# A change to a kernel

A Trainium2 kernel in Tile for eight cores. Each change is traced through the code before it is run; then its result is given, and at the end why.

## The inputs

From the reference program:

~~~python
kernel_name = 'mk_adj_resnorm_d4_adj_512_bc7d25'
~~~

The reference program's inputs, by name, type and shape, before any split over the cores:

~~~text
x: bfloat16 [128, 128, 512]
adj: bfloat16 [128, 128, 128]
L0_gnn_kernel: bfloat16 [512, 512]
L0_gnn_bias: bfloat16 [512]
L1_gnn_W_qk: bfloat16 [128, 512]
L1_gnn_W_v: bfloat16 [512, 512]
L2_gnn_W: bfloat16 [512, 1024]
L3_gnn_W: bfloat16 [512, 512]
L3_gnn_b: bfloat16 [512]
~~~

## The kernel

This version passes the check below.

~~~python
from concourse import bass, mybir
from concourse.libnrt import PhysicalAddress, get_dma_mask_from_physical, logical_to_physical_core_id
from concourse.masks import make_identity
BF = mybir.dt.bfloat16
F32 = mybir.dt.float32
ALU = mybir.AluOpType
ACTF = mybir.ActivationFunctionType
X = mybir.AxisListType.X
NB = 16
G = 2
N = 128
D = 512
C = D // 128
def input_shard_spec():
    every = ("core_a", "core_b", "hbm")
    return {"x": (every, None, None), "adj": (every, None, None)}
def kernel(tc, ins, outs):
    nc = tc.nc
    x, adj = ins["x"], ins["adj"]
    out = outs[0]
    groups = NB // G
    import contextlib
    with contextlib.ExitStack() as ctx:
        const = ctx.enter_context(tc.tile_pool(name="const", bufs=1))
        big = ctx.enter_context(tc.tile_pool(name="big", bufs=1))
        raw = ctx.enter_context(tc.tile_pool(name="raw", bufs=1))
        work = ctx.enter_context(tc.tile_pool(name="work", bufs=2))
        psum = ctx.enter_context(tc.psum_pool(name="psum", bufs=2))
        ident = const.tile([128, 128], BF, name="ident")
        make_identity(nc, ident[:])
        identf = const.tile([128, 128], F32, name="identf")
        nc.vector.tensor_copy(identf[:], ident[:])
        nhalf = const.tile([128, G], F32, name="nhalf")
        nc.vector.memset(nhalf[:], -0.5)
        onescol = const.tile([128, 1], BF, name="onescol")
        nc.vector.memset(onescol[:], 1.0)
        sel0 = const.tile([128, 128], BF, name="sel0")
        nc.vector.memset(sel0[:], 0.0)
        nc.vector.memset(sel0[0:1, :], 1.0)
        b0 = const.tile([128, D], BF, name="b0")
        nc.vector.memset(b0[:], 0.0)
        adj_t = [big.tile([128, G, 128], BF, name=f"adj{g}") for g in range(groups)]
        x_t = [big.tile([128, G, D], BF, name=f"x{g}") for g in range(groups)]
        k0 = const.tile([128, C, D], BF, name="k0")
        w3 = const.tile([128, C, D], BF, name="w3")
        wv_raw = raw.tile([128, C, D], BF, name="wv_raw")
        w2_raw = raw.tile([128, C, 2 * D], BF, name="w2_raw")
        wqk_raw = raw.tile([128, D], BF, name="wqk_raw")
        b3 = const.tile([128, D], BF, name="b3")
        def load_adj(g, eng):
            eng.dma_start(out=adj_t[g][:], in_=adj[g * G:(g + 1) * G].rearrange("b n m -> n b m"))
        def load_x(g, eng):
            eng.dma_start(out=x_t[g][:], in_=x[g * G:(g + 1) * G].rearrange("b n f -> n b f"))
        load_adj(0, nc.sync)
        nc.scalar.dma_start(out=wqk_raw[:], in_=ins["L1_gnn_W_qk"][:, :])
        load_x(0, nc.sync)
        nc.scalar.dma_start(out=wv_raw[:], in_=ins["L1_gnn_W_v"].rearrange("(c p) d -> p c d", p=128))
        nc.sync.dma_start(out=k0[:], in_=ins["L0_gnn_kernel"].rearrange("(c p) o -> p c o", p=128))
        nc.scalar.dma_start(out=b0[0:1, :], in_=ins["L0_gnn_bias"][:].unsqueeze(0))
        load_adj(1, nc.scalar)
        load_x(1, nc.sync)
        nc.sync.dma_start(out=w2_raw[:], in_=ins["L2_gnn_W"].rearrange("(c p) d -> p c d", p=128))
        load_adj(2, nc.sync)
        load_x(2, nc.sync)
        nc.sync.dma_start(out=b3[:], in_=ins["L3_gnn_b"][:].unsqueeze(0).broadcast_to([128, D]))
        nc.sync.dma_start(out=w3[:], in_=ins["L3_gnn_W"].rearrange("(c p) o -> p c o", p=128))
        for g in range(3, groups):
            load_adj(g, nc.sync)
            load_x(g, nc.sync)
        wvT = const.tile([128, C, D], BF, name="wvT")
        wqkT = const.tile([128, C, 128], BF, name="wqkT")
        w2T = const.tile([128, 2 * C, D], BF, name="w2T")
        flip = [0]
        def evac(dst, src):
            flip[0] ^= 1
            if flip[0]:
                nc.vector.tensor_copy(dst, src)
            else:
                nc.scalar.copy(dst, src)
        def weight_T(dst, src_of):
            p = psum.tile([128, C, 128], BF, tag="tp", name="wt_ps")
            for j in range(C):
                nc.tensor.transpose(p[:, j, :], src_of(j), ident[:])
            evac(dst, p[:])
        def weights_l1():
            weight_T(wqkT[:], lambda j: wqk_raw[:, j * 128:(j + 1) * 128])
            for c in range(C):
                weight_T(wvT[:, c, :].rearrange("p (j e) -> p j e", j=C),
                         lambda j: wv_raw[:, j, c * 128:(c + 1) * 128])
        def weights_l2():
            for c in range(2 * C):
                weight_T(w2T[:, c, :].rearrange("p (j e) -> p j e", j=C),
                         lambda j: w2_raw[:, j, c * 128:(c + 1) * 128])
        anT = [big.tile([128, G, 128], BF, name=f"anT{g}") for g in range(groups)]
        ajT = [big.tile([128, G, 128], BF, name=f"ajT{g}") for g in range(groups)]
        degc = [big.tile([128, G], F32, name=f"degc{g}") for g in range(groups)]
        rs = [big.tile([128, G], F32, name=f"rs{g}") for g in range(groups)]
        def bc(ap):
            return ap.unsqueeze(2).broadcast_to([128, G, 128])
        def rsqrt(dst, src, scale, bias):
            n = src.shape[1]
            t = work.tile([128, G], F32, tag="lg", bufs=4, name="lg")
            nc.gpsimd.tensor_scalar(t[:, 0:n], src, scale, bias, ALU.mult, ALU.add)
            nc.gpsimd.tensor_tensor(dst, t[:, 0:n], nhalf[:, 0:n], ALU.pow)
        pre = {}
        def prep(g):
            a = adj_t[g]
            eng = nc.vector if g == 0 else nc.gpsimd
            deg = work.tile([128, G], F32, name="deg")
            nc.vector.tensor_reduce(out=deg[:], in_=a[:], axis=X, op=ALU.add)
            dh = work.tile([128, G], F32, name="dh")
            rsqrt(dh[:], deg[:], 1.0, 1.0)
            dg = work.tile([128, G], F32, name="dg")
            nc.vector.tensor_scalar(dg[:], deg[:], 1e-6, None, ALU.max)
            nc.vector.tensor_scalar(degc[g][:], dg[:], 0.125, None, ALU.mult)
            rdeg = work.tile([128, G], F32, name="rdeg")
            nc.vector.reciprocal(rdeg[:], dg[:])
            ah = work.tile([128, G, 128], BF, name="ah")
            eng.tensor_tensor(ah[:], a[:], ident[:].unsqueeze(1).broadcast_to([128, G, 128]), ALU.add)
            ahd = work.tile([128, G, 128], BF, name="ahd")
            eng.tensor_tensor(ahd[:], ah[:], bc(dh[:]), ALU.mult)
            ajn = work.tile([128, G, 128], BF, name="ajn")
            eng.tensor_tensor(ajn[:], a[:], bc(rdeg[:]), ALU.mult)
            pre[g] = ahd, ajn, dh
        def prep_an(g):
            ahd, _, dh = pre[g]
            p = psum.tile([128, G, 128], BF, tag="tp", name="an_ps")
            for j in range(G):
                nc.tensor.transpose(p[:, j, :], ahd[:, j, :], ident[:])
            nc.vector.tensor_tensor(anT[g][:], p[:], bc(dh[:]), ALU.mult)
        def prep_aj(g):
            _, ajn, _ = pre[g]
            p2 = psum.tile([128, G, 128], BF, tag="tp", name="aj_ps")
            for j in range(G):
                nc.tensor.transpose(p2[:, j, :], ajn[:, j, :], ident[:])
            nc.scalar.copy(ajT[g][:], p2[:])
        def prep_rs(g):
            p3 = psum.tile([128, G], F32, tag="sm", name="rs_ps")
            for j in range(G):
                nc.tensor.matmul(p3[:, j:j + 1], lhsT=anT[g][:, j, :], rhs=onescol[:], start=True, stop=True)
            nc.vector.tensor_copy(rs[g][:], p3[:])
        class LN:
            def __init__(self, name):
                self.h = work.tile([128, G, D], BF, tag="h", bufs=6, name="h")
                self.sum = work.tile([128, G], F32, tag="sum", bufs=7, name="sum")
                self.nm = work.tile([128, G], F32, tag="nm", bufs=7, name="nm")
                self.ssq = work.tile([128, G], F32, tag="ssq", bufs=7, name="ssq")
                self.rstd = work.tile([128, G], F32, tag="rstd", bufs=7, name="rstd")
            def residual(self, j, in0, scalar, op0, in1):
                nc.vector.scalar_tensor_tensor(self.h[:, j, :], in0, scalar, in1, op0, ALU.add,
                                               accum_out=self.sum[:, j:j + 1])
            def finish(self, dst_of, per=G, after=None):
                for k in range(0, G, per):
                    sl = slice(k, k + per)
                    nc.vector.tensor_scalar(self.nm[:, sl], self.sum[:, sl], -1.0 / D, None, ALU.mult)
                    for j in range(k, k + per):
                        junk = work.tile([128, D], BF, tag="junk", bufs=2, name="junk")
                        nc.scalar.activation(junk[:], self.h[:, j, :], ACTF.Square, bias=self.nm[:, j:j + 1],
                                             accum_out=self.ssq[:, j:j + 1])
                    rsqrt(self.rstd[:, sl], self.ssq[:, sl], 1.0 / D, 1e-5)
                    for j in range(k, k + per):
                        nc.vector.tensor_scalar(dst_of(j), self.h[:, j, :], self.nm[:, j:j + 1],
                                                self.rstd[:, j:j + 1], ALU.add, ALU.mult)
                    if after is not None:
                        after(k, per)
        cur = {g: x_t[g] for g in range(groups)}
        def new_x():
            return work.tile([128, G, D], BF, tag="xn", bufs=9, name="xn")
        def agg_T(xj, aT, on_act):
            p = psum.tile([128, C, 128], F32, tag="ag", name="ag_ps")
            for c in range(C):
                nc.tensor.matmul(p[:, c, :], lhsT=xj[:, c * 128:(c + 1) * 128], rhs=aT, start=True, stop=True)
            s = work.tile([128, C, 128], BF, tag="agT", bufs=3, name="agT")
            (nc.scalar.copy if on_act else nc.vector.tensor_copy)(s[:], p[:])
            return s
        def x_T(xj, tag, bufs):
            p = psum.tile([128, C, 128], BF, tag="tp", name="xT_ps")
            for c in range(C):
                nc.tensor.transpose(p[:, c, :], xj[:, c * 128:(c + 1) * 128], ident[:])
            s = work.tile([128, C, 128], BF, tag=tag, bufs=bufs, name="xT")
            nc.vector.tensor_copy(s[:], p[:])
            return s
        lns, lhs, xT1, qks, wgs, wsm, ens = {}, {}, {}, {}, {}, {}, {}
        def norm(key, g):
            xn = new_x()
            lns.pop((key, g)).finish(lambda j: xn[:, j, :])
            cur[g] = xn
        def l0a(g, j):
            lhs[0, g, j] = agg_T(cur[g][:, j, :], anT[g][:, j, :], True)
        def l0b(g, j):
            if j == 0:
                lns[0, g] = LN("l0")
            a = lhs.pop((0, g, j))
            p = psum.tile([128, D], F32, tag="po", name="po")
            for c in range(C):
                nc.tensor.matmul(p[:], lhsT=a[:, c, :], rhs=k0[:, c, :], start=(c == 0), stop=False)
            nc.tensor.matmul(p[:], lhsT=sel0[:], rhs=b0[:], start=False, stop=True)
            lns[0, g].residual(j, p[:], 0.0, ALU.max, cur[g][:, j, :])
            if j == G - 1:
                norm(0, g)
        def l1t(g, j):
            xT1[g, j] = x_T(cur[g][:, j, :], "xT1", 5)
        def l1q(g, j):
            t = xT1[g, j]
            p = psum.tile([128, 128], F32, tag="sm", name="qk_ps")
            for c in range(C):
                nc.tensor.matmul(p[:], lhsT=t[:, c, :], rhs=wqkT[:, c, :], start=(c == 0), stop=(c == C - 1))
            qk = work.tile([128, 128], BF, tag="qk", bufs=4, name="qk")
            nc.scalar.copy(qk[:], p[:])
            qks[g, j] = qk
        def l1k(g, j):
            if j == 0:
                wgs[g] = work.tile([128, G], F32, tag="wg", bufs=2, name="wg")
            qk = qks.pop((g, j))
            p2 = psum.tile([128, 64], F32, tag="sm", name="ak_ps")
            nc.tensor.matmul(p2[:], lhsT=ajT[g][:, j, :], rhs=qk[:, 64:128], start=True, stop=True)
            jk = work.tile([128, 64], F32, tag="jk", bufs=2, name="jk")
            nc.vector.scalar_tensor_tensor(jk[:], p2[:], degc[g][:, j:j + 1], qk[:, 0:64], ALU.mult, ALU.mult,
                                           accum_out=wgs[g][:, j:j + 1])
        def l1s(g):
            pT = psum.tile([G, 128], F32, tag="sm", name="pT")
            nc.tensor.matmul(pT[:], lhsT=wgs[g][:], rhs=identf[:], start=True, stop=True)
            nmx = work.tile([G, 1], F32, tag="nmx", name="nmx")
            nc.vector.tensor_reduce(out=nmx[:], in_=pT[:], axis=X, op=ALU.max, negate=True)
            e = work.tile([G, 128], F32, tag="e", name="e")
            es = work.tile([G, 1], F32, tag="es", name="es")
            nc.scalar.activation(e[:], pT[:], ACTF.Exp, bias=nmx[:], accum_out=es[:])
            er = work.tile([G, 1], F32, tag="er", name="er")
            nc.vector.reciprocal(er[:], es[:])
            en = work.tile([G, 128], F32, tag="en", name="en")
            nc.vector.tensor_scalar(en[:], e[:], er[:], None, ALU.mult)
            ens[g] = en
        def l1w(g):
            pw = psum.tile([128, G], F32, tag="sm", name="pw")
            nc.tensor.matmul(pw[:], lhsT=ens.pop(g)[:], rhs=identf[0:G, 0:G], start=True, stop=True)
            w = work.tile([128, G], F32, tag="wsm", bufs=3, name="wsm")
            nc.vector.tensor_copy(w[:], pw[:])
            wsm[g] = w
        def l1v(g, j):
            if j == 0:
                lns[1, g] = LN("l1")
            t = xT1.pop((g, j))
            p = psum.tile([128, D], F32, tag="po", name="po")
            for c in range(C):
                nc.tensor.matmul(p[:], lhsT=t[:, c, :], rhs=wvT[:, c, :], start=(c == 0), stop=(c == C - 1))
            lns[1, g].residual(j, p[:], wsm[g][:, j:j + 1], ALU.mult, cur[g][:, j, :])
            if j == G - 1:
                norm(1, g)
        def l2a(g, j):
            xj = cur[g][:, j, :]
            lhs[2, g, j] = x_T(xj, "xT2", 3), agg_T(xj, ajT[g][:, j, :], True)
        def l2b(g, j):
            if j == 0:
                lns[2, g] = LN("l2")
            t, a = lhs.pop((2, g, j))
            p = psum.tile([128, D], F32, tag="po", name="po")
            for c in range(C):
                nc.tensor.matmul(p[:], lhsT=t[:, c, :], rhs=w2T[:, c, :], start=(c == 0), stop=False)
            for c in range(C):
                nc.tensor.matmul(p[:], lhsT=a[:, c, :], rhs=w2T[:, C + c, :], start=False, stop=(c == C - 1))
            lns[2, g].residual(j, p[:], 0.0, ALU.max, cur[g][:, j, :])
            if j == G - 1:
                norm(2, g)
        def l3a(g, j):
            xj = cur[g][:, j, :]
            rb = work.tile([128, D], BF, tag="rb", bufs=2, name="rb")
            nc.gpsimd.tensor_scalar(rb[:], b3[:], rs[g][:, j:j + 1], 0.0, ALU.mult, ALU.add)
            xb = work.tile([128, D], BF, tag="xb", bufs=2, name="xb")
            nc.gpsimd.tensor_tensor(xb[:], rb[:], xj, ALU.add)
            lhs[3, g, j] = agg_T(xj, anT[g][:, j, :], True), xb
        def l3b(g, j):
            if j == 0:
                lns[3, g] = LN("l3")
            a, xb = lhs.pop((3, g, j))
            p = psum.tile([128, D], F32, tag="po", name="po")
            for c in range(C):
                nc.tensor.matmul(p[:], lhsT=a[:, c, :], rhs=w3[:, c, :], start=(c == 0), stop=(c == C - 1))
            lns[3, g].residual(j, p[:], 1.0, ALU.mult, xb[:])
            if j == G - 1:
                y = yout[g]
                lns.pop((3, g)).finish(lambda j: y[:, j, :], per=1 if g == groups - 1 else G,
                                       after=lambda k, per: ship(g, k, per))
        yout = x_t
        dram = ctx.enter_context(tc.tile_pool(name="dram", bufs=1, space=bass.MemoryType.DRAM))
        in_dram = 4
        land = [dram.tile([7, G, N, D], BF, name=f"land{g}") if g < in_dram else
                big.tile([128, 7, G, D], BF, name=f"land{g}") for g in range(groups)]
        cc = ctx.enter_context(tc.collective(replica_groups=[list(range(8))],
                                             shared_outs=[t[:] for t in land], sems=groups + 1))
        def phys_of(logical, pa):
            return logical_to_physical_core_id(logical % 128, pa.node_id, trn_type="TRN2")
        def ship(g, k, per):
            recv = cc.sems[g + (k > 0)]
            sl = slice(k, k + per)
            b0_ = g * G + k
            for arm in tc.SwitchCoreId([mybir.EngineType.Pool, mybir.EngineType.SP], n=512):
                rank = arm.logical % 8
                root = arm.logical - rank
                pa = arm.pa
                tgt = phys_of(root, pa)
                if rank:
                    dst = (land[g][rank - 1, sl].rearrange("b n f -> n b f") if g < in_dram
                           else land[g][:, rank - 1, sl])
                    cc.remote_dma(dst, yout[g][:, sl], remote_sem=recv, pid=tgt % 8, routing_id=pa.rid,
                                  dma_engine_mask=get_dma_mask_from_physical(pa.phys, tgt))
                else:
                    cc.wait_entry_barrier(synchronizes=[land[g][:]])
                    nc.sync.dma_start(out=out[b0_:b0_ + per].rearrange("b n f -> n b f"), in_=yout[g][:, sl])
                    total = sum(bin(get_dma_mask_from_physical(phys_of(root + r, pa), pa.phys)).count("1")
                                for r in range(1, 8))
                    got = land[g][:, sl] if g < in_dram else land[g][:, :, sl]
                    cc.wait_inc(recv, total, acquire=[got])
                    for r in range(1, 8):
                        b = r * NB + b0_
                        if g < in_dram:
                            nc.sync.dma_start(out=out[b:b + per], in_=land[g][r - 1, sl])
                        else:
                            nc.sync.dma_start(out=out[b:b + per].rearrange("b n f -> n b f"),
                                              in_=land[g][:, r - 1, sl])
        heavy = []
        ok = lambda g: 0 <= g < groups
        for t in range(groups + 3):
            a, b, c, d = t, t - 1, t - 2, t - 3
            lead = []
            if ok(b):
                lead = [[(l1t, b, 0), (l1t, b, 1)], [(l1q, b, 0), (l1q, b, 1)], [(l1k, b, 0), (l1k, b, 1)], [(l1s, b)]]
            slot = []
            if ok(a):
                slot += [((l0b, a, j), (l0a, a, j)) for j in range(G)]
            if ok(c):
                slot += [((l2b, c, j), (l2a, c, j)) for j in range(G)]
            nv = len(slot)
            if ok(b):
                slot += [((l1v, b, j), None) for j in range(G)]
            if ok(d):
                slot += [((l3b, d, j), (l3a, d, j)) for j in range(G)]
            now = [[] for _ in slot]
            for i, items in enumerate(lead):
                now[min(i, nv)] += items
            if ok(b):
                now[nv] += [(l1w, b)]
            if ok(t + 1):
                now[-1] += [(prep_an, t + 1), (prep_aj, t + 1), (prep_rs, t + 1)]
            if t == 1:
                now[1] += [(weights_l2,)]
            heavy += [(h, l, n) for (h, l), n in zip(slot, now)]
        def run(item):
            item[0](*item[1:])
        with tc.manual_schedule(engines={mybir.EngineType.PE}):
            prep(0)
            weights_l1()
            prep_an(0)
            prep_aj(0)
            prep_rs(0)
            prep(1)
            run(heavy[0][1])
            for i, (h, _, now) in enumerate(heavy):
                if h[0] is l0b and h[2] == 0 and ok(h[1] + 2):
                    prep(h[1] + 2)
                for item in now:
                    run(item)
                if i + 1 < len(heavy) and heavy[i + 1][1] is not None:
                    run(heavy[i + 1][1])
                run(h)
~~~

## The check

Each version is built for the chip and then run in the instruction-level simulator with its race detector on. The run must end, and the outputs must be finite and agree with the reference within bounds. A version can fail by a data race, a semaphore race, a deadlock, NaN or inf, wrong values, a read of memory that it has not written, or a refusal by the build. The simulator fills memory that was never written with NaN and refuses most reads of bytes that still belong to an earlier tile. Tile gives a tile its slot at its first write; tiles of one tag take their slots in the order in which the code first writes them, while other ready work may be reordered; a deadlock over slots is found when the kernel is built.

## Change 1, to the kernel above

~~~diff
--- before.py
+++ after.py
@@ -34,11 +34,7 @@
         nc.vector.memset(nhalf[:], -0.5)
         onescol = const.tile([128, 1], BF, name="onescol")
         nc.vector.memset(onescol[:], 1.0)
-        sel0 = const.tile([128, 128], BF, name="sel0")
-        nc.vector.memset(sel0[:], 0.0)
-        nc.vector.memset(sel0[0:1, :], 1.0)
         b0 = const.tile([128, D], BF, name="b0")
-        nc.vector.memset(b0[:], 0.0)
         adj_t = [big.tile([128, G, 128], BF, name=f"adj{g}") for g in range(groups)]
         x_t = [big.tile([128, G, D], BF, name=f"x{g}") for g in range(groups)]
         k0 = const.tile([128, C, D], BF, name="k0")
@@ -52,19 +48,21 @@
         def load_x(g, eng):
             eng.dma_start(out=x_t[g][:], in_=x[g * G:(g + 1) * G].rearrange("b n f -> n b f"))
         load_adj(0, nc.sync)
-        nc.scalar.dma_start(out=wqk_raw[:], in_=ins["L1_gnn_W_qk"][:, :])
-        load_x(0, nc.sync)
-        nc.scalar.dma_start(out=wv_raw[:], in_=ins["L1_gnn_W_v"].rearrange("(c p) d -> p c d", p=128))
+        load_x(0, nc.scalar)
         nc.sync.dma_start(out=k0[:], in_=ins["L0_gnn_kernel"].rearrange("(c p) o -> p c o", p=128))
-        nc.scalar.dma_start(out=b0[0:1, :], in_=ins["L0_gnn_bias"][:].unsqueeze(0))
-        load_adj(1, nc.scalar)
+        nc.scalar.dma_start(out=b0[:], in_=ins["L0_gnn_bias"][:].unsqueeze(0).broadcast_to([128, D]))
+        load_adj(1, nc.sync)
+        nc.sync.dma_start(out=wqk_raw[:], in_=ins["L1_gnn_W_qk"][:, :])
         load_x(1, nc.sync)
-        nc.sync.dma_start(out=w2_raw[:], in_=ins["L2_gnn_W"].rearrange("(c p) d -> p c d", p=128))
+        nc.sync.dma_start(out=wv_raw[:], in_=ins["L1_gnn_W_v"].rearrange("(c p) d -> p c d", p=128))
         load_adj(2, nc.sync)
         load_x(2, nc.sync)
+        nc.sync.dma_start(out=w2_raw[:], in_=ins["L2_gnn_W"].rearrange("(c p) d -> p c d", p=128))
+        load_adj(3, nc.sync)
+        load_x(3, nc.sync)
         nc.sync.dma_start(out=b3[:], in_=ins["L3_gnn_b"][:].unsqueeze(0).broadcast_to([128, D]))
         nc.sync.dma_start(out=w3[:], in_=ins["L3_gnn_W"].rearrange("(c p) o -> p c o", p=128))
-        for g in range(3, groups):
+        for g in range(4, groups):
             load_adj(g, nc.sync)
             load_x(g, nc.sync)
         wvT = const.tile([128, C, D], BF, name="wvT")
@@ -82,15 +80,14 @@
             for j in range(C):
                 nc.tensor.transpose(p[:, j, :], src_of(j), ident[:])
             evac(dst, p[:])
-        def weights_l1():
+        def t_wqk():
             weight_T(wqkT[:], lambda j: wqk_raw[:, j * 128:(j + 1) * 128])
-            for c in range(C):
-                weight_T(wvT[:, c, :].rearrange("p (j e) -> p j e", j=C),
-                         lambda j: wv_raw[:, j, c * 128:(c + 1) * 128])
-        def weights_l2():
-            for c in range(2 * C):
-                weight_T(w2T[:, c, :].rearrange("p (j e) -> p j e", j=C),
-                         lambda j: w2_raw[:, j, c * 128:(c + 1) * 128])
+        def t_wv(c):
+            weight_T(wvT[:, c, :].rearrange("p (j e) -> p j e", j=C),
+                     lambda j: wv_raw[:, j, c * 128:(c + 1) * 128])
+        def t_w2(c):
+            weight_T(w2T[:, c, :].rearrange("p (j e) -> p j e", j=C),
+                     lambda j: w2_raw[:, j, c * 128:(c + 1) * 128])
         anT = [big.tile([128, G, 128], BF, name=f"anT{g}") for g in range(groups)]
         ajT = [big.tile([128, G, 128], BF, name=f"ajT{g}") for g in range(groups)]
         degc = [big.tile([128, G], F32, name=f"degc{g}") for g in range(groups)]
@@ -135,7 +132,7 @@
                 nc.tensor.transpose(p2[:, j, :], ajn[:, j, :], ident[:])
             nc.scalar.copy(ajT[g][:], p2[:])
         def prep_rs(g):
-            p3 = psum.tile([128, G], F32, tag="sm", name="rs_ps")
+            p3 = psum.tile([128, G], F32, tag="sm", bufs=1, name="rs_ps")
             for j in range(G):
                 nc.tensor.matmul(p3[:, j:j + 1], lhsT=anT[g][:, j, :], rhs=onescol[:], start=True, stop=True)
             nc.vector.tensor_copy(rs[g][:], p3[:])
@@ -149,23 +146,20 @@
             def residual(self, j, in0, scalar, op0, in1):
                 nc.vector.scalar_tensor_tensor(self.h[:, j, :], in0, scalar, in1, op0, ALU.add,
                                                accum_out=self.sum[:, j:j + 1])
-            def finish(self, dst_of, per=G, after=None):
-                for k in range(0, G, per):
-                    sl = slice(k, k + per)
-                    nc.vector.tensor_scalar(self.nm[:, sl], self.sum[:, sl], -1.0 / D, None, ALU.mult)
-                    for j in range(k, k + per):
-                        junk = work.tile([128, D], BF, tag="junk", bufs=2, name="junk")
-                        nc.scalar.activation(junk[:], self.h[:, j, :], ACTF.Square, bias=self.nm[:, j:j + 1],
-                                             accum_out=self.ssq[:, j:j + 1])
-                    rsqrt(self.rstd[:, sl], self.ssq[:, sl], 1.0 / D, 1e-5)
-                    for j in range(k, k + per):
-                        nc.vector.tensor_scalar(dst_of(j), self.h[:, j, :], self.nm[:, j:j + 1],
-                                                self.rstd[:, j:j + 1], ALU.add, ALU.mult)
-                    if after is not None:
-                        after(k, per)
+            def finish(self, dst_of, k, per):
+                sl = slice(k, k + per)
+                nc.vector.tensor_scalar(self.nm[:, sl], self.sum[:, sl], -1.0 / D, None, ALU.mult)
+                for j in range(k, k + per):
+                    junk = work.tile([128, D], BF, tag="junk", bufs=2, name="junk")
+                    nc.scalar.activation(junk[:], self.h[:, j, :], ACTF.Square, bias=self.nm[:, j:j + 1],
+                                         accum_out=self.ssq[:, j:j + 1])
+                rsqrt(self.rstd[:, sl], self.ssq[:, sl], 1.0 / D, 1e-5)
+                for j in range(k, k + per):
+                    nc.vector.tensor_scalar(dst_of(j), self.h[:, j, :], self.nm[:, j:j + 1],
+                                            self.rstd[:, j:j + 1], ALU.add, ALU.mult)
         cur = {g: x_t[g] for g in range(groups)}
         def new_x():
-            return work.tile([128, G, D], BF, tag="xn", bufs=9, name="xn")
+            return work.tile([128, G, D], BF, tag="xn", bufs=11, name="xn")
         def agg_T(xj, aT, on_act):
             p = psum.tile([128, C, 128], F32, tag="ag", name="ag_ps")
             for c in range(C):
@@ -180,45 +174,57 @@
             s = work.tile([128, C, 128], BF, tag=tag, bufs=bufs, name="xT")
             nc.vector.tensor_copy(s[:], p[:])
             return s
-        lns, lhs, xT1, qks, wgs, wsm, ens = {}, {}, {}, {}, {}, {}, {}
-        def norm(key, g):
-            xn = new_x()
-            lns.pop((key, g)).finish(lambda j: xn[:, j, :])
-            cur[g] = xn
+        lns, lhs, xT1, qks, wgs, wsm, ens, nxt = {}, {}, {}, {}, {}, {}, {}, {}
+        def norm(key, g, j):
+            per = per_of(g)
+            if j == 0:
+                nxt[g] = new_x()
+            if (j + 1) % per == 0:
+                xn = nxt[g]
+                lns[key, g].finish(lambda i: xn[:, i, :], j + 1 - per, per)
+            if j == G - 1:
+                cur[g] = nxt[g]
+        def per_of(g):
+            return 1 if g >= groups - 2 else G
+        def now_x(g, j):
+            return cur[g][:, j, :]
+        def bias_ps(b, scale):
+            p = psum.tile([128, D], F32, tag="po", bufs=3, name="po")
+            nc.scalar.activation(p[:], b[:], ACTF.Copy, scale=scale)
+            return p
         def l0a(g, j):
-            lhs[0, g, j] = agg_T(cur[g][:, j, :], anT[g][:, j, :], True)
+            lhs[0, g, j] = bias_ps(b0, 1.0), agg_T(cur[g][:, j, :], anT[g][:, j, :], True)
         def l0b(g, j):
             if j == 0:
                 lns[0, g] = LN("l0")
-            a = lhs.pop((0, g, j))
-            p = psum.tile([128, D], F32, tag="po", name="po")
-            for c in range(C):
-                nc.tensor.matmul(p[:], lhsT=a[:, c, :], rhs=k0[:, c, :], start=(c == 0), stop=False)
-            nc.tensor.matmul(p[:], lhsT=sel0[:], rhs=b0[:], start=False, stop=True)
+            p, a = lhs.pop((0, g, j))
+            for c in range(C):
+                nc.tensor.matmul(p[:], lhsT=a[:, c, :], rhs=k0[:, c, :], start=False, stop=(c == C - 1))
             lns[0, g].residual(j, p[:], 0.0, ALU.max, cur[g][:, j, :])
-            if j == G - 1:
-                norm(0, g)
+            norm(0, g, j)
         def l1t(g, j):
-            xT1[g, j] = x_T(cur[g][:, j, :], "xT1", 5)
-        def l1q(g, j):
-            t = xT1[g, j]
-            p = psum.tile([128, 128], F32, tag="sm", name="qk_ps")
-            for c in range(C):
-                nc.tensor.matmul(p[:], lhsT=t[:, c, :], rhs=wqkT[:, c, :], start=(c == 0), stop=(c == C - 1))
-            qk = work.tile([128, 128], BF, tag="qk", bufs=4, name="qk")
+            xT1[g, j] = x_T(cur[g][:, j, :], "xT1", 6)
+        def l1q(g):
+            p = psum.tile([128, G, 128], F32, tag="sm", bufs=1, name="qk_ps")
+            for j in range(G):
+                for c in range(C):
+                    nc.tensor.matmul(p[:, j, :], lhsT=xT1[g, j][:, c, :], rhs=wqkT[:, c, :],
+                                     start=(c == 0), stop=(c == C - 1))
+            qk = work.tile([128, G, 128], BF, tag="qk", bufs=3, name="qk")
             nc.scalar.copy(qk[:], p[:])
-            qks[g, j] = qk
-        def l1k(g, j):
-            if j == 0:
-                wgs[g] = work.tile([128, G], F32, tag="wg", bufs=2, name="wg")
-            qk = qks.pop((g, j))
-            p2 = psum.tile([128, 64], F32, tag="sm", name="ak_ps")
-            nc.tensor.matmul(p2[:], lhsT=ajT[g][:, j, :], rhs=qk[:, 64:128], start=True, stop=True)
-            jk = work.tile([128, 64], F32, tag="jk", bufs=2, name="jk")
-            nc.vector.scalar_tensor_tensor(jk[:], p2[:], degc[g][:, j:j + 1], qk[:, 0:64], ALU.mult, ALU.mult,
-                                           accum_out=wgs[g][:, j:j + 1])
+            qks[g] = qk
+        def l1k(g):
+            wgs[g] = work.tile([128, G], F32, tag="wg", bufs=2, name="wg")
+            qk = qks.pop(g)
+            p2 = psum.tile([128, G, 64], F32, tag="sm", bufs=1, name="ak_ps")
+            for j in range(G):
+                nc.tensor.matmul(p2[:, j, :], lhsT=ajT[g][:, j, :], rhs=qk[:, j, 64:128], start=True, stop=True)
+            for j in range(G):
+                jk = work.tile([128, 64], F32, tag="jk", bufs=2, name="jk")
+                nc.vector.scalar_tensor_tensor(jk[:], p2[:, j, :], degc[g][:, j:j + 1], qk[:, j, 0:64], ALU.mult,
+                                               ALU.mult, accum_out=wgs[g][:, j:j + 1])
         def l1s(g):
-            pT = psum.tile([G, 128], F32, tag="sm", name="pT")
+            pT = psum.tile([G, 128], F32, tag="sm", bufs=1, name="pT")
             nc.tensor.matmul(pT[:], lhsT=wgs[g][:], rhs=identf[:], start=True, stop=True)
             nmx = work.tile([G, 1], F32, tag="nmx", name="nmx")
             nc.vector.tensor_reduce(out=nmx[:], in_=pT[:], axis=X, op=ALU.max, negate=True)
@@ -231,7 +237,7 @@
             nc.vector.tensor_scalar(en[:], e[:], er[:], None, ALU.mult)
             ens[g] = en
         def l1w(g):
-            pw = psum.tile([128, G], F32, tag="sm", name="pw")
+            pw = psum.tile([128, G], F32, tag="sm", bufs=1, name="pw")
             nc.tensor.matmul(pw[:], lhsT=ens.pop(g)[:], rhs=identf[0:G, 0:G], start=True, stop=True)
             w = work.tile([128, G], F32, tag="wsm", bufs=3, name="wsm")
             nc.vector.tensor_copy(w[:], pw[:])
@@ -240,12 +246,11 @@
             if j == 0:
                 lns[1, g] = LN("l1")
             t = xT1.pop((g, j))
-            p = psum.tile([128, D], F32, tag="po", name="po")
+            p = psum.tile([128, D], F32, tag="po", bufs=3, name="po")
             for c in range(C):
                 nc.tensor.matmul(p[:], lhsT=t[:, c, :], rhs=wvT[:, c, :], start=(c == 0), stop=(c == C - 1))
             lns[1, g].residual(j, p[:], wsm[g][:, j:j + 1], ALU.mult, cur[g][:, j, :])
-            if j == G - 1:
-                norm(1, g)
+            norm(1, g, j)
         def l2a(g, j):
             xj = cur[g][:, j, :]
             lhs[2, g, j] = x_T(xj, "xT2", 3), agg_T(xj, ajT[g][:, j, :], True)
@@ -253,44 +258,40 @@
             if j == 0:
                 lns[2, g] = LN("l2")
             t, a = lhs.pop((2, g, j))
-            p = psum.tile([128, D], F32, tag="po", name="po")
+            p = psum.tile([128, D], F32, tag="po", bufs=3, name="po")
             for c in range(C):
                 nc.tensor.matmul(p[:], lhsT=t[:, c, :], rhs=w2T[:, c, :], start=(c == 0), stop=False)
             for c in range(C):
                 nc.tensor.matmul(p[:], lhsT=a[:, c, :], rhs=w2T[:, C + c, :], start=False, stop=(c == C - 1))
             lns[2, g].residual(j, p[:], 0.0, ALU.max, cur[g][:, j, :])
-            if j == G - 1:
-                norm(2, g)
+            norm(2, g, j)
         def l3a(g, j):
-            xj = cur[g][:, j, :]
-            rb = work.tile([128, D], BF, tag="rb", bufs=2, name="rb")
-            nc.gpsimd.tensor_scalar(rb[:], b3[:], rs[g][:, j:j + 1], 0.0, ALU.mult, ALU.add)
-            xb = work.tile([128, D], BF, tag="xb", bufs=2, name="xb")
-            nc.gpsimd.tensor_tensor(xb[:], rb[:], xj, ALU.add)
-            lhs[3, g, j] = agg_T(xj, anT[g][:, j, :], True), xb
+            lhs[3, g, j] = bias_ps(b3, rs[g][:, j:j + 1]), agg_T(cur[g][:, j, :], anT[g][:, j, :], True)
         def l3b(g, j):
             if j == 0:
                 lns[3, g] = LN("l3")
-            a, xb = lhs.pop((3, g, j))
-            p = psum.tile([128, D], F32, tag="po", name="po")
-            for c in range(C):
-                nc.tensor.matmul(p[:], lhsT=a[:, c, :], rhs=w3[:, c, :], start=(c == 0), stop=(c == C - 1))
-            lns[3, g].residual(j, p[:], 1.0, ALU.mult, xb[:])
-            if j == G - 1:
+            p, a = lhs.pop((3, g, j))
+            for c in range(C):
+                nc.tensor.matmul(p[:], lhsT=a[:, c, :], rhs=w3[:, c, :], start=False, stop=(c == C - 1))
+            lns[3, g].residual(j, p[:], 1.0, ALU.mult, cur[g][:, j, :])
+            per = per_of(g)
+            if (j + 1) % per == 0:
                 y = yout[g]
-                lns.pop((3, g)).finish(lambda j: y[:, j, :], per=1 if g == groups - 1 else G,
-                                       after=lambda k, per: ship(g, k, per))
+                lns[3, g].finish(lambda i: y[:, i, :], j + 1 - per, per)
+                ship(g, j + 1 - per, per)
         yout = x_t
         dram = ctx.enter_context(tc.tile_pool(name="dram", bufs=1, space=bass.MemoryType.DRAM))
+        units = [(g, k) for g in range(groups) for k in range(0, G, per_of(g))]
         in_dram = 4
-        land = [dram.tile([7, G, N, D], BF, name=f"land{g}") if g < in_dram else
-                big.tile([128, 7, G, D], BF, name=f"land{g}") for g in range(groups)]
+        land = [dram.tile([7, per_of(g), N, D], BF, name=f"land{g}_{k}") if u < in_dram else
+                big.tile([128, 7, per_of(g), D], BF, name=f"land{g}_{k}") for u, (g, k) in enumerate(units)]
         cc = ctx.enter_context(tc.collective(replica_groups=[list(range(8))],
-                                             shared_outs=[t[:] for t in land], sems=groups + 1))
+                                             shared_outs=[t[:] for t in land], sems=len(units)))
         def phys_of(logical, pa):
             return logical_to_physical_core_id(logical % 128, pa.node_id, trn_type="TRN2")
         def ship(g, k, per):
-            recv = cc.sems[g + (k > 0)]
+            u = units.index((g, k))
+            recv = cc.sems[u]
             sl = slice(k, k + per)
             b0_ = g * G + k
             for arm in tc.SwitchCoreId([mybir.EngineType.Pool, mybir.EngineType.SP], n=512):
@@ -299,66 +300,60 @@
                 pa = arm.pa
                 tgt = phys_of(root, pa)
                 if rank:
-                    dst = (land[g][rank - 1, sl].rearrange("b n f -> n b f") if g < in_dram
-                           else land[g][:, rank - 1, sl])
+                    dst = land[u][rank - 1].rearrange("b n f -> n b f") if u < in_dram else land[u][:, rank - 1]
                     cc.remote_dma(dst, yout[g][:, sl], remote_sem=recv, pid=tgt % 8, routing_id=pa.rid,
                                   dma_engine_mask=get_dma_mask_from_physical(pa.phys, tgt))
                 else:
-                    cc.wait_entry_barrier(synchronizes=[land[g][:]])
+                    cc.wait_entry_barrier(synchronizes=[land[u][:]])
                     nc.sync.dma_start(out=out[b0_:b0_ + per].rearrange("b n f -> n b f"), in_=yout[g][:, sl])
                     total = sum(bin(get_dma_mask_from_physical(phys_of(root + r, pa), pa.phys)).count("1")
                                 for r in range(1, 8))
-                    got = land[g][:, sl] if g < in_dram else land[g][:, :, sl]
-                    cc.wait_inc(recv, total, acquire=[got])
-                    for r in range(1, 8):
-                        b = r * NB + b0_
-                        if g < in_dram:
-                            nc.sync.dma_start(out=out[b:b + per], in_=land[g][r - 1, sl])
-                        else:
-                            nc.sync.dma_start(out=out[b:b + per].rearrange("b n f -> n b f"),
-                                              in_=land[g][:, r - 1, sl])
-        heavy = []
-        ok = lambda g: 0 <= g < groups
-        for t in range(groups + 3):
-            a, b, c, d = t, t - 1, t - 2, t - 3
-            lead = []
-            if ok(b):
-                lead = [[(l1t, b, 0), (l1t, b, 1)], [(l1q, b, 0), (l1q, b, 1)], [(l1k, b, 0), (l1k, b, 1)], [(l1s, b)]]
-            slot = []
-            if ok(a):
-                slot += [((l0b, a, j), (l0a, a, j)) for j in range(G)]
-            if ok(c):
-                slot += [((l2b, c, j), (l2a, c, j)) for j in range(G)]
-            nv = len(slot)
-            if ok(b):
-                slot += [((l1v, b, j), None) for j in range(G)]
-            if ok(d):
-                slot += [((l3b, d, j), (l3a, d, j)) for j in range(G)]
-            now = [[] for _ in slot]
-            for i, items in enumerate(lead):
-                now[min(i, nv)] += items
-            if ok(b):
-                now[nv] += [(l1w, b)]
-            if ok(t + 1):
-                now[-1] += [(prep_an, t + 1), (prep_aj, t + 1), (prep_rs, t + 1)]
-            if t == 1:
-                now[1] += [(weights_l2,)]
-            heavy += [(h, l, n) for (h, l), n in zip(slot, now)]
+                    cc.wait_inc(recv, total, acquire=[land[u][:]])
+                    rest = out.rearrange("(r q) n f -> r q n f", q=NB)[1:8, b0_:b0_ + per]
+                    if u < in_dram:
+                        nc.sync.dma_start(out=rest, in_=land[u][:])
+                    else:
+                        for i in range(per):
+                            nc.sync.dma_start(out=rest[:, i].rearrange("r n f -> n r f"), in_=land[u][:, :, i])
+        L0, V, L2, L3 = (l0a, l0b), (None, l1v), (l2a, l2b), (l3a, l3b)
+        order = [(L0, 0), (L0, 1), (L0, 2), (L0, 3), (V, 0), (L0, 4), (V, 1), (L2, 0),
+                 (L0, 5), (L2, 1), (V, 2), (L3, 0), (L0, 6), (L2, 2), (V, 3), (L3, 1),
+                 (L0, 7), (L2, 3), (V, 4), (L3, 2), (V, 5), (L2, 4), (L3, 3), (V, 6), (L2, 5), (L3, 4),
+                 (V, 7), (L2, 6), (L3, 5)]
+        heavy = [(kind, g, j) for kind, g in order for j in range(G)]
+        heavy += [(L3, 6, 0), (L2, 7, 0), (L2, 7, 1), (L3, 6, 1), (L3, 7, 0), (L3, 7, 1)]
+        light = [[] for _ in heavy]
+        def first(kind, g):
+            return heavy.index((kind, g, 0))
+        for g in range(groups):
+            v = first(V, g)
+            for back, items in ((5, [(l1t, g, 0), (l1t, g, 1)]), (4, [(l1q, g)]),
+                                (3, [(l1k, g)]), (2, [(l1s, g)]), (0, [(l1w, g)])):
+                light[v - back] += items
+            if g:
+                a = first(L0, g)
+                light[max(a - 2, 0)] += [(prep_an, g)]
+                light[a] += [(prep_aj, g)]
+                light[a + 1] += [(prep_rs, g)]
+                light[max(a - 8, 0)].insert(0, (prep, g))
+        for c in range(C):
+            light[c] += [(t_wv, c)]
+        light[0] += [(t_wqk,)]
+        for c in range(2 * C):
+            light[C + c] += [(t_w2, c)]
         def run(item):
             item[0](*item[1:])
         with tc.manual_schedule(engines={mybir.EngineType.PE}):
             prep(0)
-            weights_l1()
             prep_an(0)
+            l0a(0, 0)
             prep_aj(0)
             prep_rs(0)
-            prep(1)
-            run(heavy[0][1])
-            for i, (h, _, now) in enumerate(heavy):
-                if h[0] is l0b and h[2] == 0 and ok(h[1] + 2):
-                    prep(h[1] + 2)
-                for item in now:
+            for i, ((_, b), g, j) in enumerate(heavy):
+                for item in light[i]:
                     run(item)
-                if i + 1 < len(heavy) and heavy[i + 1][1] is not None:
-                    run(heavy[i + 1][1])
-                run(h)
+                if i + 1 < len(heavy):
+                    (a, _), g1, j1 = heavy[i + 1]
+                    if a is not None:
+                        a(g1, j1)
+                b(g, j)
~~~

### Trace

1. The diff, in order.
 - `sel0` and the `b0` memset go; `b0` is now filled by a broadcast DMA over all 128 partitions.
 - The load DMAs change order and queue.
 - `weights_l1` and `weights_l2` become `t_wqk`, `t_wv(c)` and `t_w2(c)` (PSUM tag `tp`).
 - Tag `sm` goes to one slot and tag `po` to three.
 - `finish` handles one span (k, per); `xn` goes from 9 to 11 bufs; `norm` takes j, with `nxt`.
 - `bias_ps` seeds a `po` bank by ScalarE; `l0b` and `l3b` run their matmuls with `start=False`. `rb` and `xb` go.
 - `l1q` and `l1k` handle both j in one `sm` tile; `qk` has 3 bufs and `xT1` has 6.
 - `land` becomes ten units, with one semaphore per unit; the output DMAs are merged.
 - The schedule is rebuilt as `order`, `heavy` and `light`, with `prep` placed through `insert(0, ...)`.

2. `b0`: `broadcast_to([128, D])` writes all 128 partitions, and `bias_ps(b0, 1.0)` reads them all. No unwritten byte is left by the lost memset. The reordered loads still write every tile that is read, and Tile orders each read after its DMA.

3. PSUM banks: `tp` 2, `ag` 2, `sm` 1, `po` 3, giving 8 of 8. `qk_ps` is 2 × 128 × 4 = 1024 bytes, within one bank. It fits exactly.

4. Does one `sm` slot block? `qk_ps`, `ak_ps`, `pT`, `pw` and `rs_ps` are each written and evacuated before the next in code order, and no evacuation needs a later `sm` tile. In `l1q` the j = 1 group's `start=True` clears written-bits in the bank, but group j = 0 is already finished and clearing leaves its data. This closes.

5. Seeded `po`: `nc.scalar.activation(p[:], b[:], ACTF.Copy, scale=scale)` writes fp32 into PSUM, which ScalarE may do. The matmuls then run with `start=False`. The Trainium skill's PSUM page states that ScalarE writes leave the bits alone and that such a matmul adds where the bit is set and overwrites where it is clear. Once any matmul has written all 512 columns, the bits are set on every partition. For the first use of each of the three banks, the result depends on the initial bits: the page says all set after `nrt_init`, and otherwise as the last kernel left them. In a fresh process the seed survives; the simulator's initial state is not printed. This stays a possible value fault, not a certain one.

6. Slots of `po`: at step i the live tiles are that of item i and, through the look-ahead, that of item i + 1. That is two of three, and the order of first writes follows the PE order. No cycle appears here.

7. Landing units: `per_of` is 1 for g = 6 and 7, so `units` has 6 + 2 + 2 = 10 entries and `sems=len(units)` matches `recv = cc.sems[u]`. SBUF landing is 2 × 14 KiB + 4 × 7 KiB = 56 KiB, as 4 × 14 KiB was before. `rest` is [7, per, 128, 512], the shape of a DRAM unit; for an SBUF unit `rest[:, i]` rearranged is [128, 7, 512], the shape of `land[u][:, :, i]`. The shapes agree.

8. Order of layers, in `heavy` indices (two per entry). L0 starts for g = 0..7 are 0, 2, 4, 6, 10, 16, 24, 32. V0 is at 8, so `l1t(0)` is at 3, after L0 of g = 0 at 0 and 1. V7 is at 52, so `l1t(7)` is at 47, after 33. At the tail the order is (L3,6,0) 58, (L2,7,0) 59, (L2,7,1) 60, (L3,6,1) 61, (L3,7,0) 62; `l3a(7,0)` runs at i = 61, after `norm(2, 7, 1)` at 60. Each `cur[g]` is current when it is read.

9. Placement of `prep`: `light[max(a - 8, 0)].insert(0, (prep, g))`, in a loop over ascending g.
 - g = 1: a = 2, `light[0] += [(prep_an, 1)]`, then `prep(1)` is inserted in front.
 - g = 2: a = 4, `prep_an(2)` goes to `light[2]`; max(−4, 0) = 0, so `prep(2)` is put in front of `prep(1)`.
 - g = 3: a = 6, `prep_an(3)` goes to `light[4]`; max(−2, 0) = 0, so `prep(3)` comes in front of both.
 - g = 4: index 2; g = 5: index 8. Neither touches `light[0]`.
 `light[0]` thus reads: prep(3), prep(2), prep(1), prep_an(1), t_wv(0), t_wqk.

10. Does the reversal matter to the slots? `ahd = work.tile([128, G, 128], BF, name="ahd")` has no `bufs`, so tag `ahd` has the pool's two slots. First writes come in code order: group 0, 3, 2, 1.
 - Group 0 takes one slot and group 3 the other.
 - Group 2 needs group 0's slot. Its reader `prep_an(0)` is early in the PE order, so it is released.
 - Group 1 needs the slot of group 3 or of group 2; group 3's reader is `nc.tensor.transpose(p[:, j, :], ahd[:, j, :], ident[:])` in `prep_an(3)`, in `light[4]`.

11. Can `prep_an(3)` run before group 1's `ahd` is written? The block is `tc.manual_schedule(engines={mybir.EngineType.PE})`, so PE keeps the code's order. `prep_an(1)` stands in `light[0]`, and it transposes group 1's `ahd`. It waits for that tile's write, which waits for the slot of group 3 or of group 2, which waits for `prep_an(3)` or `prep_an(2)`, both of which stand behind `prep_an(1)` on PE. The cycle is closed.

12. Could reordering elsewhere break it? The multiply that fills `ahd` is on GpSimd for g > 0, but tiles of one tag keep their first-write order, so group 1 cannot take group 2's turn. The release of group 2's slot comes from `prep_an(2)` in `light[2]`, also behind `prep_an(1)`. `dh` has the same fault (read by the evacuation in `prep_an`), and so has `ajn`, with `prep_aj(1)` in `light[2]` ahead of `prep_aj(3)` in `light[6]`. The old code never ran so: it prepared in ascending order, at most two groups ahead.

13. Weighing: the slot cycle over `ahd` holds on every schedule and would be found while the kernel is built, before any value is computed. The first-use seed question of step 5 is only possible and comes later. The forecast is a deadlock.

Verdict before the run: it deadlocks (chance of passing: 3 in 100).

### Result

The version deadlocked.

~~~text
concourse.bass_interp.DeadlockException: Deadlock detected!
Tile po_404 (needed by I-405, InstActivation from kernel.py::193) is waiting for a slot of tag 'po' (without tag= or offset=, a tile's tag is its name) of pool 'psum' (bufs=3); all of that tag's slots are held by po_239, po_323, po_349.
Tile dh_292 (needed by I-295, InstTensorTensor from kernel.py::101) is waiting for a slot of tag 'dh' (without tag= or offset=, a tile's tag is its name) of pool 'work' (bufs=2); all of that tag's slots are held by dh_258, dh_275.
Tile ajn_305 (needed by I-306, InstTensorTensor from kernel.py::120) is waiting for a slot of tag 'ajn' (without tag= or offset=, a tile's tag is its name) of pool 'work' (bufs=2); all of that tag's slots are held by ajn_271, ajn_288.
Tile ah_650 (needed by I-651, InstTensorTensor from kernel.py::116) is waiting for a slot of tag 'ah' (without tag= or offset=, a tile's tag is its name) of pool 'work' (bufs=2); all of that tag's slots are held by ah_301, ah_384.
Tile rdeg_648 (needed by I-649, InstReciprocal from kernel.py::114) is waiting for a slot of tag 'rdeg' (without tag= or offset=, a tile's tag is its name) of pool 'work' (bufs=2); all of that tag's slots are held by rdeg_299, rdeg_382.
Tile deg_921 (needed by I-922, InstTensorReduce from kernel.py::107) is waiting for a slot of tag 'deg' (without tag= or offset=, a tile's tag is its name) of pool 'work' (bufs=2); all of that tag's slots are held by deg_373, deg_639.
If the tiles on a line above must be live at the same time, raise bufs= for their tag or give some of them another tag.
Core 0, ins I-304, InstTensorTensor from kernel.py::118 deadlocked waiting for instruction I-295, InstTensorTensor from kernel.py::101 to complete in instruction I-304
Core 0, ins I-308, InstMatmult from kernel.py::126 deadlocked waiting for instruction I-304, InstTensorTensor from kernel.py::118 to complete in instruction I-308
[cut]
~~~

## Trying a fix

Steps 9 to 12 found this fault. dh_258 and dh_275 are groups 3 and 2, dh_292 is group 1, and ajn_271, ajn_288 and ajn_305 follow the same order. Pool and PE wait behind them. The repair emits prep in ascending order, before its own prep_an.

~~~diff
--- before.py
+++ after.py
@@ -333,8 +333,8 @@
             if g:
                 a = first(L0, g)
+                light[max(a - 8, 0)] += [(prep, g)]
                 light[max(a - 2, 0)] += [(prep_an, g)]
                 light[a] += [(prep_aj, g)]
                 light[a + 1] += [(prep_rs, g)]
-                light[max(a - 8, 0)].insert(0, (prep, g))
         for c in range(C):
             light[c] += [(t_wv, c)]
~~~

light[0] now starts prep(1), prep_an(1), prep(2), prep(3). Group 3 waits for group 1's dh and ahd, freed by prep_an(1), and its ajn, freed by prep_aj(1) in light[2]; neither needs group 3. prep(4) follows prep_an(2), and later groups find free slots. No tile is added. The main risk left is the seed at the first use of the three po banks, which rests on the initial written-bits. Chance of passing: 80 in 100.

The patched version stopped with an error in the simulator.

~~~text
concourse.bass_interp.WorkerFailure: Worker process crashed during simulation: 1 (exit code 1), 2 (exit code 1), 3 (exit code 1), 4 (exit code 1), 5 (exit code 1), 6 (exit code 1), 7 (exit code 1), 8 (exit code 1)
Worker 1 raised RuntimeError: I-337: start=False matmul into po_239 outside an open accumulation group in that PSUM bank (none started, already stopped, or the data belongs to another group): missing start=True?
(The other workers' errors are in this exception's `raised`, and on stderr.)
~~~

### A second try, on top of the first

The first fault is gone: the kernel now builds and simulates. A second one that it hid shows, next to step 5's concern, but as a refusal, not wrong values. po_239 is by emission order the tile of l0a(0, 0), filled by nc.scalar.activation in bias_ps. l0b then issues its first matmul, likely I-337, with start=False. No TensorE instruction had opened a group in that bank, and a ScalarE write opens none. The change dropped start=(c == 0) in l0b, and l3b has the same slip. The repair opens the group on PE while still seeding before the product. A matmul with ident over b0's 128 equal rows gives b0. One with anT over b3 gives the row sum times b3, since prep_rs sums anT with ones. Both keep the look-ahead and the bank.

~~~diff
--- before.py
+++ after.py
@@ -189,10 +189,10 @@
         def now_x(g, j):
             return cur[g][:, j, :]
-        def bias_ps(b, scale):
+        def bias_ps(b, lhsT):
             p = psum.tile([128, D], F32, tag="po", bufs=3, name="po")
-            nc.scalar.activation(p[:], b[:], ACTF.Copy, scale=scale)
+            nc.tensor.matmul(p[:], lhsT=lhsT, rhs=b[:], start=True, stop=False)
             return p
         def l0a(g, j):
-            lhs[0, g, j] = bias_ps(b0, 1.0), agg_T(cur[g][:, j, :], anT[g][:, j, :], True)
+            lhs[0, g, j] = bias_ps(b0, ident[:]), agg_T(cur[g][:, j, :], anT[g][:, j, :], True)
         def l0b(g, j):
             if j == 0:
@@ -267,5 +267,5 @@
             norm(2, g, j)
         def l3a(g, j):
-            lhs[3, g, j] = bias_ps(b3, rs[g][:, j:j + 1]), agg_T(cur[g][:, j, :], anT[g][:, j, :], True)
+            lhs[3, g, j] = bias_ps(b3, anT[g][:, j, :]), agg_T(cur[g][:, j, :], anT[g][:, j, :], True)
         def l3b(g, j):
             if j == 0:
~~~

Each seed opens its group with start=True over all 512 columns, so the following start=False matmuls add. Other groups may run between, but in other banks. PE now waits for a po slot at the seed; of three slots only item i's tile can still need later PE work, so no cycle appears. The rs tiles become unread, which is harmless. The remaining risk is a further hidden fault, such as in the landing units. Chance of passing: 86 in 100.

The patched version passed the check.

The run confirms both repairs for the check; the patched version was not run on a chip. The patch cures both faults. It gives up the ScalarE seed: both biases now go through PE, with the look-ahead kept. In the first kernel only the bias of `l0b` did, while that of `l3a` was made on GpSimd. `prep_rs` is now dead work. The `l0a` and `l3a` hunks were run only together. What the first try says of `prep(4)` leaves out its `ajn`, which waits for `prep_aj(2)` in `light[4]`; that closes no cycle. More `bufs` for the prep tags would be another place.

## Why change 1 failed

Two rules decide the deadlock: by the check, slots go in code order of first writes, and `tc.manual_schedule(engines={mybir.EngineType.PE})` fixes PE's order. Preparing in ascending order protected the first kernel.

The second fault has its own rule. In the simulator, a matmul with `start=False`, called as this kernel calls it, needs an open accumulation group in that PSUM bank, which a TensorE matmul has opened. `start=(c == 0)` gave that before the change. If only the deadlock were mended, the seed's first use of a bank on a chip would rest on written-bits left from before, as step 5 says.

On a chip. The build stops while the instructions are being ordered, so no program exists and nothing reaches a chip.

The trace in hindsight. Steps 9 to 12 decided the deadlock, and the cycle is the real one. Step 11 puts the first stop at the wrong tag in "which waits for the slot of group 3", said of the `ahd` write: I-304 waits for I-295, the write of group 1's `dh`, and it is `dh` that the message shows without a slot. The count for `ahd` is not wrong, since groups 3 and 2 take both of its slots too, but I-304 is stopped before that. Step 12 had named `dh` and `ajn` as sharing the fault.

Step 6 is false in "two of three": the seeds are ScalarE writes, which PE order does not hold back, so they can run ahead of the matmuls, and the message shows all three `po` slots held. Its finding of no cycle of its own stands.

The numbers of steps 3, 7, 8 and 9 recount correctly. Step 5 looked at the right lines, but "a possible value fault, not a certain one" falls short for this check: once the deadlock was gone, the first run refused the seeded matmul whatever the initial bits. The patched version opens each group on PE, so its result no longer depends on them.

To carry over. When a change moves the first writes of tiles, for instance by inserting at the front of lists at a clamped index, write out the resulting order of first writes per tag, and check that no tile waits for a slot that is freed only by an instruction behind that waiting tile's own reader on a manually ordered engine. Where a change drops `start=True`, find the TensorE instruction that now opens the group.
